# A change to a kernel

A Trainium2 kernel in raw Bass. Each change is traced through the code before it is run; then its result is given, and at the end why.

## The inputs

From the reference program:

~~~python
kernel_name = 'mk_decoder_postln_d1_seqx_r8_b4dd00'
~~~

The reference program's inputs, by name, type and shape:

~~~text
x: float32 [4, 256, 256]
ctx_1024: float32 [4, 256, 128]
L0_attn_wq: float32 [2048, 256]
L0_attn_wk: float32 [2048, 256]
L0_attn_wv: float32 [2048, 256]
L0_attn_wo: float32 [256, 2048]
L0_attn_q_norm_w: float32 [128]
L0_attn_k_norm_w: float32 [128]
L0_attn_rope_cos: float32 [256, 64]
L0_attn_rope_sin: float32 [256, 64]
L0_xattn_in_proj_w: float32 [256, 128]
L0_xattn_conv_w: float32 [256, 4]
L0_xattn_conv_b: float32 [256]
L0_xattn_x_proj_w: float32 [40, 256]
L0_xattn_dt_proj_w: float32 [256, 8]
L0_xattn_dt_proj_b: float32 [256]
L0_xattn_A_log: float32 [256, 16]
L0_xattn_D: float32 [256]
L0_ffn_gate_kernel: float32 [256, 8]
L0_ffn_wi_0: float32 [8, 256, 256]
L0_ffn_wi_1: float32 [8, 256, 256]
L0_ffn_wo: float32 [8, 256, 256]
~~~

## The kernel

This version passes the check below. Parts that the changes do not touch are left out, as marked.

~~~python
from contextlib import ExitStack
import numpy as np
import concourse.bass as bass
from concourse import mybir
ALU = mybir.AluOpType
ACT = mybir.ActivationFunctionType
F32 = mybir.dt.float32
F32R = mybir.dt.float32r
I32 = mybir.dt.int32
ds = bass.ds
P = 128
B, T, D = 4, 256, 256
N = B * T
NT = T // P
KD = D // P
HEADS, DH = 16, 128
G = 4
GROUPS = HEADS // G
GW = G * DH
DM, DI, DS, DC, DR = 128, 256, 16, 4, 8
NC = DI // P
E, M = 8, 256
KM = M // P
CAP = 50.0
RMS_EPS, LN_EPS = 1e-6, 1e-5
CAP_SCALE = DH ** -0.5 / CAP
MAGIC = float(0x5F3759DF)
HI, LO = 0, 1
K, Q, V = 0, 1, 2
FILLS = [(K, 0), (Q, 0), (K, 1), (Q, 1), (V, 0), (V, 1)]
NF = len(FILLS)
K_TURN, O_TURN, Q_TURN, Y_TURN, TURNS, EVACS, FIRST = 0, 2, 4, 6, 7, 6, 4
NEWTON = 3
CHAIN = 3 + 3 * NEWTON
def build(nc, xT, x, wkqv, woT, qw, kw, cosT, sinT, ctxT, in_projT, channels, x_projT,
          dt_projT, gate, experts, out):
    with ExitStack() as ctx:
        def sb(name, shape, dt=F32):
            return ctx.enter_context(nc.sbuf_tensor(name, shape, dt))
        def sem(name):
            return ctx.enter_context(nc.semaphore(name))
        bank = [ctx.enter_context(nc.psum_tensor(f"bank{i}", [P, 512], F32)) for i in range(8)]
# ... lines 43 to 66 left out
        rz = sb("rz", [P, 2, NT])
# ... lines 68 to 76 left out
        cb_s, db_s, dsk_s = chan[:, :, 0], chan[:, :, 1], chan[:, :, 2]
        cw_s, al_s = chan[:, :, 3:3 + DC], chan[:, :, 3 + DC:3 + DC + DS]
        a_s = sb("a_s", [P, NC, DS])
        u_s = sb("u_s", [P, NC, N])
        delta = sb("delta", [P, NC, N])
        du = sb("du", [P, NC, N])
        y_m = sb("y_m", [P, NC, N])
# ... lines 84 to 99 left out
        cwt = sb("cwt", [P, B * NT, E])
        m1 = sb("m1", [P, B * NT])
        m2 = sb("m2", [P, B * NT])
        mr = sb("mr", [P, B * NT])
        w1 = sb("w1", [P, B * NT])
        w2 = sb("w2", [P, B * NT])
        h_odd = sb("h_odd", [P, 2, KM, 512], F32R)
        xT_raw = [o_s[:, :, :].rearrange("p t n -> p (t n)"), oT[:, :, :].rearrange("p h t -> p (h t)")]
        xd_s = pT[:, :, :].rearrange("p a b -> p (a b)")[:, 0:N]
        one_p = xn[:, :, :, :].rearrange("p b t d -> p (b t d)").rearrange("p (c n) -> p c n", c=NC)
        wq_raw = wraw[:, :].rearrange("p (x k n) -> p x k n", x=3, k=KD)
        wq_hl = whl[:, :, :].rearrange("p h (x k n) -> p h x k n", x=3, k=KD)
        wf_raw = wraw[:, :].rearrange("p (s m k n) -> p s m k n", s=2, m=3, k=KD)
# ... lines 113 to 122 left out
        s_wraw = [sem(f"raw_loaded{x}") for x in range(3)]
        s_xn = sem("xn_loaded")
        s_eraw = [sem(f"expert_loaded{p}") for p in range(2)]
        s_const, s_ones = sem("constants_made"), sem("ones_made")
        s_inproj, s_conv, s_u, s_xdbl, s_xds, s_xdhi, s_xdhl = (sem(n) for n in (
            "inproj_done", "conv_tap", "u_ready", "xdbl_done", "xdbl_copied", "xdbl_high", "xdbl_split"))
        s_dt, s_z, s_e, s_w, s_ln, s_drop, s_log1p, s_delta = (sem(n) for n in (
            "dt_done", "z_read", "exp_of_z", "one_plus", "ln_done", "dropped", "log1p_done", "delta_ready"))
        s_du, s_ready, s_tap0 = sem("du_ready"), sem("a_ready"), sem("conv_first_tap")
        s_xhi, s_xsplit, s_fac = sem("x_high"), sem("x_split"), sem("factors")
        s_whi, s_split = sem("w_high"), [sem(f"w_split{x}") for x in range(3)]
        s_proj, s_copied, s_squared, s_stat, s_scaled = (sem(n) for n in (
            "projected", "proj_copied", "squared", "norm_step", "q_scaled"))
        s_turned, s_evac, s_yadd, s_scores, s_tanh, s_exp, s_masked = (sem(n) for n in (
            "turned", "turn_copied", "y_added", "scored", "tanh_done", "exp_done", "masked"))
        s_pv, s_rz, s_onorm = sem("pv_done"), sem("z_inverted"), sem("o_normed")
        s_fcur, s_ystart = sem("score_factors"), sem("y_started")
        s_cur, s_bc, s_bcfree, s_dA, s_dbu, s_scan, s_ysum = (sem(n) for n in (
            "group_columns", "bc_spread", "bc_used", "dA_ready", "dbu_ready", "scanned", "y_summed"))
# ... lines 142 to 148 left out
        def bcast(ap, shape):
            return ap.broadcast_to(shape)
        @block.sync
        def _(sp):
# ... lines 153 to 168 left out
            with sp.Fori(0, GROUPS - 1) as i:
                for x_ in range(3):
                    sp.wait_ge(s_split[x_], i + 1)
                    src = wkqv[ds(i + 1, 1), x_].rearrange("o (k p) n -> p (o k) n", p=P)
                    sp.dma_start(wq_raw[:, x_], src).then_inc(s_wraw[x_], 16)
            sp.wait_ge(s_delta, 2)
            sp.dma_start(xn[:, :, :, :], x.rearrange("(b t p) d -> p b t d", p=P, t=NT)).then_inc(s_xn, 16)
            for x_ in range(3):
# ... lines 177 to 191 left out
        def _(pe):
            def three_pass(dst, pairs):
                for n, (s, m) in enumerate(pairs):
                    pe.matmul(dst, s[HI], m[HI], start=n == 0, stop=False)
                    pe.matmul(dst, s[HI], m[LO], start=False, stop=False)
                    last = pe.matmul(dst, s[LO], m[HI], start=False, stop=n == len(pairs) - 1)
                return last
            def fill(U, b, f, first_of_group=None):
                part, t = FILLS[f]
                if isinstance(U, int) and U == 0:
                    if f >= 2:
                        pe.wait_ge(s_copied, f - 1)
                else:
                    pe.wait_ge(s_copied, U * NF + (f - 1))
                if first_of_group is not None:
                    pe.wait_ge(s_split[part], first_of_group + 1)
                at = b * T + t * P
                pairs = [((xhl[:, HI, k, at:at + P], xhl[:, LO, k, at:at + P]),
                          (wq_hl[:, HI, part, k, :], wq_hl[:, LO, part, k, :])) for k in range(KD)]
                three_pass(proj[f % 2][:, :], pairs).then_inc(s_proj, 1)
            pe.wait_ge(s_inw, 16)
            for half in range(2):
                pe.wait_ge(s_ctx[half], 16)
                for c in range(NC):
                    pe.matmul(bank[2 + 2 * half + c][:, :], in_w[:, c * P:(c + 1) * P],
                              ctx_s[:, half * 512:(half + 1) * 512], start=True, stop=True).then_inc(s_inproj, 1)
            def x_dbl(half):
                pe.wait_ge(s_u, 2 * half + 2)
                pe.wait_ge(s_small, 16 * 2)
                for c in range(NC):
                    last = pe.matmul(bank[6 + half][:, :], xp_w[:, c, :], u_s[:, c, half * 512:(half + 1) * 512],
                                     start=c == 0, stop=c == NC - 1)
                last.then_inc(s_xdbl, 1)
            def dt(half):
                pe.wait_ge(s_xds, half + 1)
                for c in range(NC):
                    pe.matmul(bank[2 + 2 * half + c][:, :], dt_w[:, c * P:(c + 1) * P],
                              xd_s[:, half * 512:(half + 1) * 512], start=True, stop=True).then_inc(s_dt, 1)
            pe.wait_ge(s_xsplit, KD)
            fill(0, 0, 0, 0)
            x_dbl(0)
            dt(0)
            fill(0, 0, 1, 0)
            fill(0, 0, 2)
            fill(0, 0, 3)
            x_dbl(1)
            fill(0, 0, 4, 0)
            dt(1)
            fill(0, 0, 5)
            def turns(n, src):
                for h in range(G):
                    last = pe.transpose(turn[n % 2][:, h * P:(h + 1) * P], src[:, h * DH:(h + 1) * DH], ident[:, :])
                last.then_inc(s_turned, 1)
            def turn_k(V_, t, n):
                pe.wait_ge(s_copied, V_ * NF + (2 * t + 1))
                turns(n, qk[:, 2 * t])
            def turn_q(V_, t, n):
                pe.wait_ge(s_scaled, V_ * 2 + (t + 1))
                turns(n, qk[:, 2 * t + 1])
            def scores(U, h):
                if h == 0:
                    pe.wait_ge(s_evac, U * EVACS + FIRST)
                if h >= 2:
                    pe.wait_ge(s_tanh, U * 4 + (h - 1))
                pe.matmul(score[h % 2][:, 0:T], kT[:, h, 0:P], qT[:, h, :], start=True, stop=True)
                pe.matmul(score[h % 2][:, T:T + P], kT[:, h, P:T], qT[:, h, P:T],
                          start=True, stop=True).then_inc(s_scores, 1)
            def values(U, u, h):
                pe.wait_ge(s_masked, U * 4 + (h + 1))
                if h == 0:
                    pe.wait_ge(s_copied, U * NF + NF)
                else:
                    pe.wait_ge(s_onorm, U * 4 + h)
                W = DH + 1
                pe.matmul(pv_bank[:, 0:W], pT[:, h, 0:P], v_s[:, u % 2, 0, h, :], start=True, stop=True)
                pe.matmul(pv_bank[:, T:T + W], pT[:, h, P:2 * P], v_s[:, u % 2, 0, h, :], start=True, stop=False)
                pe.matmul(pv_bank[:, T:T + W], pT[:, h, 2 * P:3 * P], v_s[:, u % 2, 1, h, :],
                          start=False, stop=True).then_inc(s_pv, 1)
            def spread(U, i, u, j):
                if u == 0 and j == 0:
                    pe.wait_ge(s_cur, i + 1)
                pe.wait_ge(s_bcfree, U * 4 + (j + 1))
                for s in range(2):
                    one_hot = bcast(sel[:, s * G + j:s * G + j + 1], [P, P])
                    for part in (HI, LO):
                        last = pe.matmul(bc_bank[:, s * T:(s + 1) * T], one_hot, xd_hl[:, part, u * T:(u + 1) * T],
                                         start=part == HI, stop=part == LO)
                last.then_inc(s_bc, 1)
            def turn_o(U, t, n):
                if t == 0:
                    pe.wait_ge(s_onorm, U * 4 + G)
                turns(n, o_s[:, t])
            def project_out(i, n):
                for t in range(NT):
                    for h in range(G):
                        w = wo_s[:, ds(i * G + h, 1), :].rearrange("p o n -> p (o n)")
                        last = pe.matmul(turn[n % 2][:, t * D:(t + 1) * D], oT[:, h, t * P:(t + 1) * P], w,
                                         start=h == 0, stop=h == G - 1)
                last.then_inc(s_turned, 1)
            def unit(i, u, after, after2):
                U = i * B + u
                first, second = (i + 1 if u == B - 1 else None), (i + 1 if u == B - 2 else None)
                n0 = TURNS * u
                evacs = U * EVACS + FIRST
                def ahead(f):
                    if f >= 2 and after:
                        fill(U + 1, (u + 1) % B, f, first if f == 4 else None)
                    if f < 2 and after2:
                        if f == 0 and u == 0:
                            pe.wait_ge(s_xsplit, 2 * KD)
                        fill(U + 2, (u + 2) % B, f, second)
                spread(U, i, u, 0)
                scores(U, 0)
                scores(U, 1)
                ahead(2)
                scores(U, 2)
                values(U, u, 0)
                ahead(3)
                spread(U, i, u, 1)
                scores(U, 3)
                values(U, u, 1)
                ahead(4)
                values(U, u, 2)
                if after:
                    pe.wait_ge(s_evac, evacs)
                    turn_k(U + 1, 0, n0 + K_TURN)
                    pe.wait_ge(s_yadd, U + 1)
                    turn_k(U + 1, 1, n0 + K_TURN + 1)
                ahead(5)
                values(U, u, 3)
                spread(U, i, u, 2)
                ahead(0)
                if after:
                    pe.wait_ge(s_evac, evacs + (K_TURN + 1))
                    turn_o(U, 0, n0 + O_TURN)
                    pe.wait_ge(s_evac, evacs + (K_TURN + 2))
                    turn_o(U, 1, n0 + O_TURN + 1)
                else:
                    turn_o(U, 0, n0)
                    pe.wait_ge(s_yadd, U + 1)
                    turn_o(U, 1, n0 + 1)
                ahead(1)
                if after:
                    for t in range(NT):
                        pe.wait_ge(s_evac, evacs + (O_TURN + t + 1))
                        turn_q(U + 1, t, n0 + Q_TURN + t)
                spread(U, i, u, 3)
                if after:
                    pe.wait_ge(s_evac, evacs + (Q_TURN + 1))
                    project_out(i, n0 + Y_TURN)
                else:
                    pe.wait_ge(s_evac, evacs + 2)
                    project_out(i, n0 + 2)
# ... lines 345 to 382 left out
            def hidden(S, e, slot, half):
                if half == 0:
                    pe.wait_ge(s_esplit, e + 1)
                for m in range(KM):
                    if not (isinstance(S, int) and S == 0):
                        pe.wait_ge(s_h, S * 2 + (m - 1))
                    for w, s_done in ((0, s_h0), (1, s_h1)):
                        pairs = [((wf_hl[:, HI, slot, w, k, m * P:(m + 1) * P], wf_hl[:, LO, slot, w, k, m * P:(m + 1) * P]),
                                  (xhl[:, HI, k, half * 512:(half + 1) * 512], xhl[:, LO, k, half * 512:(half + 1) * 512]))
                                 for k in range(KD)]
                        three_pass(bank[2 * m + w][:, :], pairs).then_inc(s_done, 1)
            def down(S, slot, par):
                pe.wait_ge(s_hlo, S * 2 + 2)
                for r in range(2):
                    pe.wait_ge(s_outfree, S * 2 + (r + 1))
                    for t in range(2):
                        at = (2 * r + t) * P
                        pairs = [((h_hl[par][:, HI, m, at:at + P], h_hl[par][:, LO, m, at:at + P]),
                                  (wf_hl[:, HI, slot, 2, m, :], wf_hl[:, LO, slot, 2, m, :])) for m in range(KM)]
                        last = three_pass(bank[4 + r][:, t * D:(t + 1) * D], pairs)
                    last.then_inc(s_out, 1)
            pe.wait_ge(s_x2hl, B)
            hidden(0, 0, 0, 0)
            def experts_pair(i, last_pair):
                for q in range(4):
                    S = i * 4 + q
                    if not (last_pair and q == 3):
                        nq = (q + 1) % 4
                        e = i * 2 + ((q + 1) // 2)
                        hidden(S + 1, e, nq // 2, nq % 2)
                    down(S, q // 2, q % 2)
# ... lines 414 to 417 left out
        def _(act):
            def copy_proj(U, par, f):
                part, t = FILLS[f]
                act.wait_ge(s_proj, U * NF + (f + 1))
                if part == V:
                    act.activation(v_s[:, par, t, :, 0:DH], proj[f % 2][:, :].rearrange("p (h d) -> p h d", h=G),
                                   ACT.Copy).then_inc(s_copied, 1)
                else:
                    if not (isinstance(U, int) and U == 0):
                        act.wait_ge(s_squared, U * 4 + (f - 3))
                    act.activation(qk[:, f, :], proj[f % 2][:, :], ACT.Copy).then_inc(s_copied, 1)
            for k in range(KD):
                act.dma_start(xT_raw[k], xT[k * P:(k + 1) * P, :]).then_inc(s_x, 16)
            for x_ in range(3):
                act.dma_start(wq_raw[:, x_], wkqv[0, x_].rearrange("(k p) n -> p k n", p=P)).then_inc(s_wraw[x_], 16)
            def high_x(half):
                for k in range(KD):
                    act.activation(xhl[:, HI, k, half * 512:(half + 1) * 512], xT_raw[k][:, half * 512:(half + 1) * 512],
                                   ACT.Copy).then_inc(s_xhi, 1)
            def high_w(part):
                act.wait_ge(s_wraw[part], 16)
                act.activation(wq_hl[:, HI, part], wq_raw[:, part], ACT.Copy).then_inc(s_whi, 1)
            def silu_u(half):
                for c in range(NC):
                    act.wait_ge(s_conv, half * (DC - 1) * NC + (DC - 2) * NC + c + 1)
                    act.activation(u_s[:, c, half * 512:(half + 1) * 512], y_m[:, c, half * 512:(half + 1) * 512],
                                   ACT.Silu, bias=cb_s[:, c:c + 1]).then_inc(s_u, 1)
            def copy_xdbl(half):
                act.wait_ge(s_xdbl, half + 1)
                act.activation(xd_s[:, half * 512:(half + 1) * 512], bank[6 + half][:, :], ACT.Copy).then_inc(s_xds, 1)
            def read_z(half):
                at = slice(half * 512, (half + 1) * 512)
                for c in range(NC):
                    z = bank[2 + 2 * half + c][:, :]
                    act.wait_ge(s_dt, 2 * half + c + 1)
                    act.activation(du[:, c, at], z, ACT.Abs, bias=db_s[:, c:c + 1])
                    last = act.activation(y_m[:, c, at], z, ACT.Relu, bias=db_s[:, c:c + 1])
                last.then_inc(s_z, 1)
            def exp_z(half):
                at = slice(half * 512, (half + 1) * 512)
                act.wait_ge(s_z, half + 1)
                act.activation(delta[:, :, at], du[:, :, at], ACT.Exp, scale=-1.0).then_inc(s_e, 1)
            def ln_z(half):
                at = slice(half * 512, (half + 1) * 512)
                act.wait_ge(s_w, half + 1)
                act.wait_ge(s_e, half + 1)
                act.activation(du[:, :, at], one_p[:, :, at], ACT.Ln).then_inc(s_ln, 1)
            def first_tap(half):
                for c in range(NC):
                    act.wait_ge(s_inproj, 2 * half + c + 1)
                    act.activation(y_m[:, c, half * 512:(half + 1) * 512], bank[2 + 2 * half + c][:, :], ACT.Copy,
                                   scale=cw_s[:, c, DC - 1:DC]).then_inc(s_tap0, 1)
            act.wait_ge(s_chan, 16)
            first_tap(0)
            act.wait_ge(s_x, 16 * KD)
            high_x(0)
            high_w(K)
            first_tap(1)
            high_w(Q)
            high_x(1)
            high_w(V)
            silu_u(0)
            copy_proj(0, 0, 0)
            copy_xdbl(0)
            read_z(0)
            silu_u(1)
            copy_proj(0, 0, 1)
            exp_z(0)
            act.activation(a_s[:, :, :], al_s[:, :, :], ACT.Exp).then_inc(s_ready, 1)
            copy_proj(0, 0, 2)
            copy_proj(0, 0, 3)
            copy_xdbl(1)
            ln_z(0)
            copy_proj(0, 0, 4)
            read_z(1)
            exp_z(1)
            copy_proj(0, 0, 5)
            def turned(n, count):
                act.wait_ge(s_turned, count + 1)
                return turn[n % 2][:, :].rearrange("p (h t) -> p h t", h=G)
            def copy_turned(dst, t, n, count):
                act.activation(dst[:, :, t * P:(t + 1) * P], turned(n, count), ACT.Copy).then_inc(s_evac, 1)
            def copy_k(t, n, count):
                src = turned(n, count)
                for h in range(G):
                    last = act.activation(kT[:, h, t * P:(t + 1) * P], src[:, h, :], ACT.Copy, scale=f_cur[:, h:h + 1])
                last.then_inc(s_evac, 1)
            def softcap(U, u, h):
                act.wait_ge(s_scores, U * 4 + (h + 1))
                act.activation(pT[:, h, 0:T], score[h % 2][:, 0:T], ACT.Tanh, scale=rs[:, u % 2, 0, h:h + 1])
                act.activation(pT[:, h, T:T + P], score[h % 2][:, T:T + P], ACT.Tanh,
                               scale=rs[:, u % 2, 2, h:h + 1]).then_inc(s_tanh, 1)
            def exps(U, h):
                act.wait_ge(s_tanh, U * 4 + (h + 1))
                act.activation(pT[:, h, :], pT[:, h, :], ACT.Exp, scale=CAP).then_inc(s_exp, 1)
            def decay(U, u, j):
                if u == 2 and j == 0:
                    act.wait_ge(s_delta, 2)
                act.wait_ge(s_scan, U * 4 + (j + 1))
                for c in range(NC):
                    last = act.activation(dA[:, j % 2, c, :], delta[:, c, u * T:(u + 1) * T], ACT.Exp,
                                          scale=a_cur[:, c, j:j + 1])
                last.then_inc(s_dA, 1)
            def unit(i, u, after, after2):
                U = i * B + u
                n0, count = TURNS * u, U * TURNS + FIRST
                def ahead(f):
                    if f >= 2 and after:
                        copy_proj(U + 1, (u + 1) % 2, f)
                    if f < 2 and after2:
                        copy_proj(U + 2, u % 2, f)
                softcap(U, u, 0)
                exps(U, 0)
                softcap(U, u, 1)
                exps(U, 1)
                ahead(2)
                softcap(U, u, 2)
                exps(U, 2)
                ahead(3)
                decay(U, u, 1)
                softcap(U, u, 3)
                exps(U, 3)
                ahead(4)
                if after:
                    if u == B - 1:
                        act.wait_ge(s_fcur, i + 2)
                    copy_k(0, n0 + K_TURN, count + K_TURN)
                    copy_k(1, n0 + K_TURN + 1, count + (K_TURN + 1))
                decay(U, u, 2)
                ahead(5)
                decay(U, u, 3)
                ahead(0)
                for t in range(NT):
                    k = (O_TURN if after else 0) + t
                    copy_turned(oT, t, n0 + k, count + k)
                if after:
                    for t in range(NT):
                        copy_turned(qT, t, n0 + Q_TURN + t, count + (Q_TURN + t))
                ahead(1)
                if after:
                    if u == B - 1:
                        act.wait_ge(s_cur, i + 2)
                    decay(U + 1, (u + 1) % B, 0)
            act.wait_ge(s_fcur, 1)
            for t in range(NT):
                copy_k(t, t, t)
            ln_z(1)
            copy_proj(1, 1, 0)
            for t in range(NT):
                copy_turned(qT, t, t, NT + t)
            copy_proj(1, 1, 1)
            act.wait_ge(s_delta, 1)
            act.wait_ge(s_cur, 1)
            decay(0, 0, 0)
# ... lines 572 to 576 left out
            for b in range(B):
                act.wait_ge(s_mid, b + 1)
                act.activation(tanh_s[:, b], y_acc[:, b], ACT.Tanh, scale=0.5).then_inc(s_tanh, 1)
            for b in range(B):
                act.wait_ge(s_x2T, b + 1)
                act.activation(x2T[:, :, b * T:(b + 1) * T], bank[b % 4][:, :].rearrange("p (k t) -> p k t", k=KD),
                               ACT.Copy).then_inc(s_x2c, 1)
            act.wait_ge(s_ge, 1)
            act.activation(w1[:, :], m2[:, :], ACT.Exp).then_inc(s_ge, 1)
            def silu(S, m):
                act.wait_ge(s_h0, S * 2 + (m + 1))
                act.activation(sg[:, m, :], bank[2 * m][:, :], ACT.Silu).then_inc(s_sg, 1)
            def high(S, par, m):
                act.wait_ge(s_h, S * 2 + (m + 1))
                act.activation(h_hl[par][:, HI, m, :], h32[:, par, m, :], ACT.Copy).then_inc(s_hhi, 1)
            def step(S, par):
                silu(S, 0)
                silu(S, 1)
                high(S, par, 0)
                high(S, par, 1)
# ... lines 597 to 600 left out
        def _(dve):
            dve.memset(xp_w[:, :, :], 0.0)
            dve.memset(dt_w[:, :], 0.0).then_inc(s_zeroed, 1)
            dve.memset(rz[:, :, :], 0.0).then_inc(s_scan, 2)
            dve.wait_ge(s_chan, 16)
            for half in range(2):
                for tap in range(1, DC):
                    for c in range(NC):
# ... lines 609 to 612 left out
                        if tap == 1:
                            dve.wait_ge(s_tap0, n + 1)
                        else:
                            dve.wait_ge(s_conv, half * (DC - 1) * NC + (tap - 2) * NC + c + 1)
                        dve.scalar_tensor_tensor(out=acc, in0=src, scalar=w, in1=acc, op0=ALU.mult,
                                                 op1=ALU.add).then_inc(s_conv, 1)
            def split_high(i, part):
                dve.wait_ge(s_wraw[part], i * 16 + 16)
                dve.tensor_copy(wq_hl[:, HI, part], wq_raw[:, part]).then_inc(s_whi, 1)
            def split(i, part):
                split_high(i, part)
                dve.wait_ge(s_whi, i * 3 + (part + 1))
                dve.tensor_tensor(wq_hl[:, LO, part], wq_raw[:, part], wq_hl[:, HI, part].bitcast(F32),
                                  ALU.subtract).then_inc(s_split[part], 1)
            dve.wait_ge(s_tab, 96)
            dve.tensor_tensor(cos_s[:, :], cos_s[:, :], cos_s[:, :], ALU.mult)
# ... lines 629 to 632 left out
            dve.tensor_scalar(f_s[:, :], f_s[:, :], norm_w[:, 0:1], norm_w[:, 1:2], ALU.mult, ALU.mult).then_inc(s_fac, 1)
            def squares_of(U, x_):
                dve.wait_ge(s_copied, U * NF + (x_ + 1))
                if not (isinstance(U, int) and U == 0 and x_ == 0):
                    dve.wait_ge(s_squared, U * 4 + x_)
                for h in range(G):
                    col = qk[:, x_, h * DH:(h + 1) * DH]
                    last = dve.tensor_tensor_reduce(squares[:, h * DH:(h + 1) * DH], col, col, 1.0, 0.0, ALU.mult, ALU.add, ss[:, x_, h:h + 1])
                last.then_inc(s_squared, 1)
# ... lines 642 to 655 left out
            def norm_factors(U, par):
                c2 = CAP_SCALE ** 2
                def first():
                    dve.wait_ge(s_squared, U * 4 + 4)
                    dve.tensor_scalar(nx[:, 1::2, :], ss[:, 1::2, :], 1.0 / DH, RMS_EPS, ALU.mult, ALU.add)
                    return dve.tensor_scalar(nx[:, 0::2, :], ss[:, 0::2, :], 1.0 / (DH * c2), RMS_EPS / c2, ALU.mult, ALU.add)
                return chain_steps(nx[:, :, :], ny[:, :, :], nt[:, :, :], first, rs[:, par], s_stat, U * CHAIN)
            def run(steps, n=CHAIN):
                for _ in range(n):
                    next(steps, None)
            def one_plus(half):
                at = slice(half * 512, (half + 1) * 512)
                dve.wait_ge(s_e, half + 1)
                dve.tensor_scalar(one_p[:, :, at], delta[:, :, at], 1.0, None, ALU.add).then_inc(s_w, 1)
            def make_delta(half):
                at = slice(half * 512, (half + 1) * 512)
                dve.wait_ge(s_ln, half + 1)
                for c in range(NC):
                    last = dve.scalar_tensor_tensor(out=one_p[:, c, at], in0=one_p[:, c, at], scalar=-1.0, in1=delta[:, c, at],
                                                    op0=ALU.add, op1=ALU.subtract)
                last.then_inc(s_drop, 1)
                yield
                dve.wait_ge(s_drop, half + 1)
                dve.tensor_tensor(du[:, :, at], du[:, :, at], one_p[:, :, at], ALU.subtract).then_inc(s_log1p, 1)
                yield
                dve.wait_ge(s_log1p, half + 1)
                dve.tensor_tensor(delta[:, :, at], du[:, :, at], y_m[:, :, at], ALU.add).then_inc(s_delta, 1)
                yield
                dve.wait_ge(s_delta, half + 1)
                dve.tensor_tensor(du[:, :, at], delta[:, :, at], u_s[:, :, at], ALU.mult).then_inc(s_du, 1)
                yield
            def split_xdbl(half):
                at = slice(half * 512, (half + 1) * 512)
                dve.wait_ge(s_xds, half + 1)
                dve.tensor_copy(xd_hl[:, HI, at], xd_s[:, at]).then_inc(s_xdhi, 1)
                dve.wait_ge(s_xdhi, half + 1)
                dve.tensor_tensor(xd_hl[:, LO, at], xd_s[:, at], xd_hl[:, HI, at].bitcast(F32), ALU.subtract).then_inc(s_xdhl, 1)
            nf0 = norm_factors(0, 0)
            d0, d1 = make_delta(0), make_delta(1)
            split_xdbl(0)
            squares_of(0, 0)
            one_plus(0)
            squares_of(0, 1)
            dve.wait_ge(s_ready, 1)
            dve.tensor_scalar(a_s[:, :, :], a_s[:, :, :], -1.0, None, ALU.mult).then_inc(s_ready, 1)
            squares_of(0, 2)
            squares_of(0, 3)
            run(nf0, 1)
            run(d0, 1)
            run(nf0, 1)
            run(d0, 1)
            run(nf0, 1)
            split_xdbl(1)
            run(nf0, 1)
            dve.memset(rz[:, :, :], 0.0).then_inc(s_bcfree, 1)
            run(nf0, 1)
            run(d0, 1)
            run(nf0, 1)
            one_plus(1)
            run(nf0, 1)
            run(d0, 1)
            run(nf0)
            dve.wait_ge(s_ready, 2)
            dve.wait_ge(s_const, 1)
            def group_columns(i):
                for s in range(2):
                    dve.tensor_scalar(sel[:, s * G:(s + 1) * G], ident[:, ds(i * G + (DR + s * DS), G)], 1.0, None, ALU.mult)
                dve.tensor_scalar(a_cur[:, :, :], a_s[:, :, ds(i * G, G)], 1.0, None, ALU.mult).then_inc(s_cur, 1)
            def bx(ap):
                return bcast(ap.rearrange("p (o t) -> p o t", o=1), [P, NC, T])
            def scan_in(U, u, j):
                dve.wait_ge(s_bc, U * 4 + (j + 1))
                dve.wait_ge(s_ysum, U * 4 + (j + 1))
                dve.tensor_tensor(hb[:, j % 2], du[:, :, u * T:(u + 1) * T], bx(bc_bank[:, 0:T]), ALU.mult).then_inc(s_dbu, 1)
            def scan(U, j):
                dve.wait_ge(s_dbu, U * 4 + (j + 1))
                dve.wait_ge(s_dA, U * 4 + (j + 1))
                for c in range(NC):
                    last = dve.tensor_tensor_scan(hb[:, j % 2, c, :], dA[:, j % 2, c, :], hb[:, j % 2, c, :], 0.0,
                                                  ALU.mult, ALU.add)
                last.then_inc(s_scan, 1)
            def scan_out(U, j):
                dve.wait_ge(s_scan, U * 4 + (j + 3))
                dve.tensor_tensor(hb[:, j % 2], hb[:, j % 2], bx(bc_bank[:, T:2 * T]), ALU.mult).then_inc(s_bcfree, 1)
            def invert_z(U, h):
                dve.wait_ge(s_pv, U * 4 + (h + 1))
                z = pv_bank[:, :].rearrange("p (t c) -> p t c", t=NT)[:, :, DH:DH + 1]
                dve.reciprocal(rz[:, h % 2, :].rearrange("p (t o) -> p t o", o=1), z).then_inc(s_rz, 1)
            def norm_o(U, h):
                dve.wait_ge(s_rz, U * 4 + (h + 1))
                o = pv_bank[:, :].rearrange("p (t c) -> p t c", t=NT)[:, :, 0:DH]
                dve.tensor_tensor(o_s[:, :, h * DH:(h + 1) * DH], o,
                                  bcast(rz[:, h % 2, :].rearrange("p (t o) -> p t o", o=1), [P, NT, DH]), ALU.mult).then_inc(s_onorm, 1)
            def unit(i, u, after, after2, splits):
                U = i * B + u
                nf = norm_factors(U + 1, (u + 1) % 2) if after else iter(())
                def ahead(f):
                    if f >= 2 and after:
                        squares_of(U + 1, f)
                    if f < 2 and after2:
                        squares_of(U + 2, f)
                def weights(part, at):
                    if splits and u == B - 2:
                        dve.wait_ge(s_copied, (U + 1) * NF + at)
                        if part == Q:
                            split(i + 1, part)
                        else:
                            split_high(i + 1, part)
                scan_in(U, u, 0)
                scan(U, 0)
                if splits and u == B - 1:
                    dve.wait_ge(s_evac, U * EVACS + FIRST)
                    dve.tensor_scalar(f_cur[:, :], f_s[:, ds(i * G + G, G)], 1.0, None, ALU.mult).then_inc(s_fcur, 1)
                scan_out(U, 0)
                invert_z(U, 0)
                ahead(2)
                norm_o(U, 0)
                weights(K, 3)
                ahead(3)
                invert_z(U, 1)
                run(nf, 1)
                norm_o(U, 1)
                run(nf, 1)
                scan_in(U, u, 1)
                run(nf, 1)
                scan(U, 1)
                run(nf, 1)
                invert_z(U, 2)
                run(nf, 1)
                norm_o(U, 2)
                scan_out(U, 1)
                run(nf, 5)
                invert_z(U, 3)
                run(nf, 1)
                norm_o(U, 3)
                weights(Q, 4)
                run(nf, 1)
                scan_in(U, u, 2)
                run(nf)
                scan(U, 2)
                scan_out(U, 2)
                ahead(0)
                scan_in(U, u, 3)
                scan(U, 3)
                if splits and u == B - 1:
                    group_columns(i + 1)
                scan_out(U, 3)
                weights(V, 6)
                ahead(1)
                n_y = TURNS * u + (Y_TURN if after else 2)
                dve.wait_ge(s_turned, U * TURNS + (FIRST + (Y_TURN if after else 2) + 1))
                dve.tensor_tensor(y_acc[:, u].rearrange("p t d -> p (t d)"), y_acc[:, u].rearrange("p t d -> p (t d)"),
                                  turn[n_y % 2][:, :], ALU.add).then_inc(s_yadd, 1)
            group_columns(0)
            dve.wait_ge(s_fac, 3)
            dve.tensor_scalar(f_cur[:, :], f_s[:, 0:G], 1.0, None, ALU.mult).then_inc(s_fcur, 1)
            squares_of(1, 0)
            run(d1, 4)
            for c in range(NC):
                last = dve.tensor_scalar(y_m[:, c, 512:N], u_s[:, c, 512:N], dsk_s[:, c:c + 1], None, ALU.mult)
            last.then_inc(s_ystart, 1)
            squares_of(1, 1)
            dve.wait_ge(s_du, 2)
            with dve.Fori(0, GROUPS - 1) as i:
                for u in range(B):
                    unit(i, u, True, True, True)
            for u in range(B):
                unit(GROUPS - 1, u, u < B - 1, u < B - 2, False)
            own = [0]
            def mark(ins):
                own[0] += 1
                ins.then_inc(s_own, 1)
            def seen():
                dve.wait_ge(s_own, own[0])
            def inverse_std(lo, hi):
                n = slice(lo, hi)
                at = own[0]
                steps = chain_steps(lx[:, n], ln_r[:, n], lt[:, n],
                                    lambda: dve.tensor_scalar(lx[:, n], mv[:, n, 1], LN_EPS, None, ALU.add),
                                    ln_r[:, n], s_own, at)
                run(steps)
                own[0] += CHAIN
            def layer_norm(buf, tiles):
                for n in tiles:
                    last = dve.bn_stats(bn[:, n, :], buf[:, n // NT, n % NT, :])
                mark(last)
                seen()
                for n in tiles:
                    last = dve.bn_aggr(mv[:, n, :], bn[:, n, :])
                mark(last)
                seen()
                inverse_std(tiles[0], tiles[-1] + 1)
                seen()
            def normalise(buf, n):
                t = buf[:, n // NT, n % NT, :]
                return dve.tensor_scalar(t, t, mv[:, n, 0:1], ln_r[:, n:n + 1], ALU.subtract, ALU.mult)
# ... lines 852 to 859 left out
            for b in range(B):
                normalise(y_acc, 2 * b)
                normalise(y_acc, 2 * b + 1).then_inc(s_mid, 1)
            dve.wait_ge(s_ysum, GROUPS * B * 4 + 2)
            for b in range(B):
                dve.wait_ge(s_tanh, GROUPS * B * 4 + b + 1)
# ... lines 866 to 885 left out
            def split_expert(e_plus, p, times):
                dve.wait_ge(s_eraw[p], times * 16)
                dve.tensor_copy(wf_hl[:, HI, p], wf_raw[:, p]).then_inc(s_ehi, 1)
                dve.wait_ge(s_ehi, e_plus)
                dve.tensor_tensor(wf_hl[:, LO, p], wf_raw[:, p], wf_hl[:, HI, p].bitcast(F32), ALU.subtract).then_inc(s_esplit, 1)
# ... lines 891 to 896 left out
            NTL = B * NT
            def wide(col):
                return bcast(col[:, :].rearrange("p (n o) -> p n o", o=1), [P, NTL, E])
            rank_w = bcast(rank[:, :].rearrange("p (o e) -> p o e", o=1), [P, NTL, E])
            AX = mybir.AxisListType.X
            def do(ins):
                mark(ins)
                seen()
# ... lines 905 to 926 left out
            def make_h(S, par, m):
                dve.wait_ge(s_sg, S * 2 + (m + 1))
                dve.wait_ge(s_h1, S * 2 + (m + 1))
                dve.tensor_tensor(h32[:, par, m, :], sg[:, m, :], bank[2 * m + 1][:, :], ALU.mult).then_inc(s_h, 1)
            def low(S, par, m):
                dve.wait_ge(s_hhi, S * 2 + (m + 1))
                dve.tensor_tensor(h_hl[par][:, LO, m, :], h32[:, par, m, :], h_hl[par][:, HI, m, :].bitcast(F32),
                                  ALU.subtract).then_inc(s_hlo, 1)
            def add_out(S, half, e):
                for r in range(2):
                    dve.wait_ge(s_out, S * 2 + (r + 1))
                    for t in range(2):
                        n = half * 4 + 2 * r + t
                        acc = xn[:, n // NT, n % NT, :]
                        w = cwt[:, n, ds(e, 1)]
                        last = dve.scalar_tensor_tensor(out=acc, in0=bank[4 + r][:, t * D:(t + 1) * D], scalar=w, in1=acc,
                                                        op0=ALU.mult, op1=ALU.add)
                    last.then_inc(s_outfree, 1)
            def make(S, par):
                make_h(S, par, 0)
                make_h(S, par, 1)
                low(S, par, 0)
                low(S, par, 1)
            make(0, 0)
            def experts_pair(i, last_pair):
                for q in range(4):
                    S = i * 4 + q
                    if not (last_pair and q == 3):
                        make(S + 1, (q + 1) % 2)
                    add_out(S, q % 2, i * 2 + q // 2)
                    if q % 2 == 1 and not last_pair:
                        p = q // 2
                        split_expert(i * 2 + (3 + p), p, i + 2)
# ... lines 960 to 971 left out
        def _(pool):
            pool.memset(y_acc[:, :, :, :], 0.0).then_inc(s_yadd, 1)
            pool.memset(ident[:, :], 0.0)
            pool.memset(causal[:, :], 1.0)
            pool.memset(v_s[:, :, :, :, DH:DH + 1], 1.0).then_inc(s_ones, 1)
            pool.wait_ge(s_ones, 1)
            pool.affine_select(out=causal[:, :], in_=causal[:, :], compare_op=ALU.is_ge, fill=0.0, base=0,
                               pattern=[[1, P]], channel_multiplier=-1)
            pool.affine_select(out=ident[:, :], in_=ident[:, :], compare_op=ALU.not_equal, fill=1.0, base=0,
                               pattern=[[-1, P]], channel_multiplier=1).then_inc(s_const, 1)
            pool.wait_ge(s_const, 1)
            def scale_q(U, par, t):
                pool.wait_ge(s_stat, U * CHAIN + CHAIN)
                q = qk[:, 2 * t + 1, :].rearrange("p (h d) -> p h d", h=G)
                f = rs[:, par, 2 * t + 1, :].rearrange("p (h o) -> p h o", o=1)
                pool.tensor_tensor(q, q, bcast(f, [P, G, DH]), ALU.mult).then_inc(s_scaled, 1)
            def mask(U, h):
                pool.wait_ge(s_exp, U * 4 + (h + 1))
                d = pT[:, h, :].rearrange("p (k t) -> p k t", k=3)[:, 0:3:2, :]
                pool.tensor_tensor(d, d, bcast(causal[:, :].rearrange("p (o t) -> p o t", o=1), [P, 2, P]),
                                   ALU.mult).then_inc(s_masked, 1)
            def sum_y(U, u, j):
                pool.wait_ge(s_bcfree, U * 4 + (j + 2))
                pool.wait_ge(s_ysum, U * 4 + (j + 2))
                if u == 2 and j == 0:
                    pool.wait_ge(s_ystart, 1)
                y = y_m[:, :, u * T:(u + 1) * T]
                pool.tensor_tensor(y, y, hb[:, j % 2], ALU.add).then_inc(s_ysum, 1)
            def split_low(i, part):
                pool.wait_ge(s_whi, i * 3 + (part + 1))
                pool.tensor_tensor(wq_hl[:, LO, part], wq_raw[:, part], wq_hl[:, HI, part].bitcast(F32),
                                   ALU.subtract).then_inc(s_split[part], 1)
            def low_x(half):
                for k in range(KD):
                    at = slice(half * 512, (half + 1) * 512)
                    pool.wait_ge(s_xhi, KD * half + k + 1)
                    pool.tensor_tensor(xhl[:, LO, k, at], xT_raw[k][:, at], xhl[:, HI, k, at].bitcast(F32),
                                       ALU.subtract).then_inc(s_xsplit, 1)
            low_x(0)
            split_low(0, K)
            split_low(0, Q)
            split_low(0, V)
            low_x(1)
            scale_q(0, 0, 0)
            scale_q(0, 0, 1)
            pool.wait_ge(s_delta, 1)
            for c in range(NC):
                last = pool.tensor_scalar(y_m[:, c, 0:512], u_s[:, c, 0:512], dsk_s[:, c:c + 1], None, ALU.mult)
            last.then_inc(s_ysum, 2)
            def unit(i, u, more, splits):
                U = i * B + u
                mask(U, 0)
                mask(U, 1)
                sum_y(U, u, 0)
                mask(U, 2)
                mask(U, 3)
                if splits and u == B - 2:
                    split_low(i + 1, K)
                sum_y(U, u, 1)
                if more:
                    scale_q(U + 1, (u + 1) % 2, 0)
                    scale_q(U + 1, (u + 1) % 2, 1)
                sum_y(U, u, 2)
                sum_y(U, u, 3)
                if splits and u == B - 2:
                    split_low(i + 1, V)
# ... lines 1038 to 1042 left out
def kernel(**inputs):
# ... lines 1044 to 1047 left out
    def grouped(w, permute):
        w = w.reshape(GROUPS, G, DH, D)
        if permute:
            w = w[:, :, halves, :]
        return w.transpose(0, 3, 1, 2).reshape(GROUPS, D, GW)
# ... lines 1053 to 1073 left out
    for name, v in arrays.items():
        v = np.ascontiguousarray(v)
        feeds[f"in_{name}"] = v
        args.append(nc.dram_tensor(f"in_{name}", v.shape, mybir.dt.from_np(v.dtype), kind="ExternalInput").ap())
    out = nc.dram_tensor("out", (N, D), F32, kind="ExternalOutput").ap()
# ... lines 1079 to 1082 left out
~~~

## The check

Each version is built for the chip and then run in the instruction-level simulator with its race detector on. The run must end, and the outputs must be finite and agree with the reference within bounds. A version can fail by a data race, a semaphore race, a deadlock, NaN or inf, wrong values, a read of memory that it has not written, or a refusal by the build. The simulator fills memory that was never written with NaN and refuses most reads of bytes that still belong to an earlier tile. The race detector takes semaphore waits and drains, with what follows from them, as order. Queue order serves between TensorE's matmuls and transposes, except in the row-tile case below; on another engine it does not order a compute instruction's write after an earlier compute instruction's read, whatever the distance. It also counts as data races, when nothing orders them, two engines on one PSUM bank and 32-partition quadrant, reads included; two matmuls from different row tiles of one tiling mode into one bank and quadrant; and two Pool instructions in which different Q7 cores both read or both write the same 16 partitions, the cores being counted from each operand's start partition. A wait on an engine's compute instruction covers its earlier compute instructions. Most reads of SBUF or PSUM bytes last written under another tensor's name are refused, padding included.

## Change 1, to the kernel above

~~~diff
--- before.py
+++ after.py
@@ -103,6 +103,7 @@
         mr = sb("mr", [P, B * NT])
         w1 = sb("w1", [P, B * NT])
         w2 = sb("w2", [P, B * NT])
+        pool_mark = sb("pool_mark", [P, 1])
         h_odd = sb("h_odd", [P, 2, KM, 512], F32R)
         xT_raw = [o_s[:, :, :].rearrange("p t n -> p (t n)"), oT[:, :, :].rearrange("p h t -> p (h t)")]
         xd_s = pT[:, :, :].rearrange("p a b -> p (a b)")[:, 0:N]
@@ -126,9 +127,10 @@
         s_const, s_ones = sem("constants_made"), sem("ones_made")
         s_inproj, s_conv, s_u, s_xdbl, s_xds, s_xdhi, s_xdhl = (sem(n) for n in (
             "inproj_done", "conv_tap", "u_ready", "xdbl_done", "xdbl_copied", "xdbl_high", "xdbl_split"))
-        s_dt, s_z, s_e, s_w, s_ln, s_drop, s_log1p, s_delta = (sem(n) for n in (
-            "dt_done", "z_read", "exp_of_z", "one_plus", "ln_done", "dropped", "log1p_done", "delta_ready"))
-        s_du, s_ready, s_tap0 = sem("du_ready"), sem("a_ready"), sem("conv_first_tap")
+        s_dt, s_z, s_e, s_w, s_ln, s_drop, s_delta = (sem(n) for n in (
+            "dt_done", "z_read", "exp_of_z", "one_plus", "ln_done", "dropped", "delta_ready"))
+        s_log1p, s_du = ([sem(f"{n}{half}") for half in range(2)] for n in ("log1p_done", "du_ready"))
+        s_ready, s_tap0 = sem("a_ready"), sem("conv_first_tap")
         s_xhi, s_xsplit, s_fac = sem("x_high"), sem("x_split"), sem("factors")
         s_whi, s_split = sem("w_high"), [sem(f"w_split{x}") for x in range(3)]
         s_proj, s_copied, s_squared, s_stat, s_scaled = (sem(n) for n in (
@@ -230,13 +232,13 @@
             pe.wait_ge(s_xsplit, KD)
             fill(0, 0, 0, 0)
             x_dbl(0)
+            x_dbl(1)
+            fill(0, 0, 1, 0)
             dt(0)
-            fill(0, 0, 1, 0)
             fill(0, 0, 2)
+            dt(1)
             fill(0, 0, 3)
-            x_dbl(1)
             fill(0, 0, 4, 0)
-            dt(1)
             fill(0, 0, 5)
             def turns(n, src):
                 for h in range(G):
@@ -462,36 +464,38 @@
                 act.wait_ge(s_w, half + 1)
                 act.wait_ge(s_e, half + 1)
                 act.activation(du[:, :, at], one_p[:, :, at], ACT.Ln).then_inc(s_ln, 1)
-            def first_tap(half):
-                for c in range(NC):
-                    act.wait_ge(s_inproj, 2 * half + c + 1)
-                    act.activation(y_m[:, c, half * 512:(half + 1) * 512], bank[2 + 2 * half + c][:, :], ACT.Copy,
-                                   scale=cw_s[:, c, DC - 1:DC]).then_inc(s_tap0, 1)
+            def first_tap(half, c):
+                act.wait_ge(s_inproj, 2 * half + c + 1)
+                act.activation(y_m[:, c, half * 512:(half + 1) * 512], bank[2 + 2 * half + c][:, :], ACT.Copy,
+                               scale=cw_s[:, c, DC - 1:DC]).then_inc(s_tap0, 1)
             act.wait_ge(s_chan, 16)
-            first_tap(0)
+            first_tap(0, 0)
             act.wait_ge(s_x, 16 * KD)
             high_x(0)
+            first_tap(0, 1)
             high_w(K)
-            first_tap(1)
+            for c in range(NC):
+                first_tap(1, c)
             high_w(Q)
+            silu_u(0)
             high_x(1)
             high_w(V)
-            silu_u(0)
             copy_proj(0, 0, 0)
+            silu_u(1)
             copy_xdbl(0)
+            copy_xdbl(1)
+            copy_proj(0, 0, 1)
             read_z(0)
-            silu_u(1)
-            copy_proj(0, 0, 1)
+            copy_proj(0, 0, 2)
             exp_z(0)
             act.activation(a_s[:, :, :], al_s[:, :, :], ACT.Exp).then_inc(s_ready, 1)
-            copy_proj(0, 0, 2)
             copy_proj(0, 0, 3)
-            copy_xdbl(1)
-            ln_z(0)
+            read_z(1)
             copy_proj(0, 0, 4)
-            read_z(1)
             exp_z(1)
             copy_proj(0, 0, 5)
+            ln_z(0)
+            ln_z(1)
             def turned(n, count):
                 act.wait_ge(s_turned, count + 1)
                 return turn[n % 2][:, :].rearrange("p (h t) -> p h t", h=G)
@@ -561,7 +565,6 @@
             act.wait_ge(s_fcur, 1)
             for t in range(NT):
                 copy_k(t, t, t)
-            ln_z(1)
             copy_proj(1, 1, 0)
             for t in range(NT):
                 copy_turned(qT, t, t, NT + t)
@@ -675,15 +678,24 @@
                                                     op0=ALU.add, op1=ALU.subtract)
                 last.then_inc(s_drop, 1)
                 yield
-                dve.wait_ge(s_drop, half + 1)
-                dve.tensor_tensor(du[:, :, at], du[:, :, at], one_p[:, :, at], ALU.subtract).then_inc(s_log1p, 1)
-                yield
-                dve.wait_ge(s_log1p, half + 1)
+                if half == 0:
+                    dve.wait_ge(s_drop, 1)
+                    dve.tensor_tensor(du[:, :, at], du[:, :, at], one_p[:, :, at], ALU.subtract).then_inc(s_log1p[0], 1)
+                    yield
+                dve.wait_ge(s_log1p[half], 1)
                 dve.tensor_tensor(delta[:, :, at], du[:, :, at], y_m[:, :, at], ALU.add).then_inc(s_delta, 1)
                 yield
+                if half == 1:
+                    return
+                dve.wait_ge(s_delta, 1)
+                dve.tensor_tensor(du[:, :, at], delta[:, :, at], u_s[:, :, at], ALU.mult).then_inc(s_du[0], 1)
+                yield
+            def start_y(half):
+                at = slice(half * 512, (half + 1) * 512)
                 dve.wait_ge(s_delta, half + 1)
-                dve.tensor_tensor(du[:, :, at], delta[:, :, at], u_s[:, :, at], ALU.mult).then_inc(s_du, 1)
-                yield
+                for c in range(NC):
+                    last = dve.tensor_scalar(y_m[:, c, at], u_s[:, c, at], dsk_s[:, c:c + 1], None, ALU.mult)
+                last.then_inc(s_ystart, 1)
             def split_xdbl(half):
                 at = slice(half * 512, (half + 1) * 512)
                 dve.wait_ge(s_xds, half + 1)
@@ -691,32 +703,6 @@
                 dve.wait_ge(s_xdhi, half + 1)
                 dve.tensor_tensor(xd_hl[:, LO, at], xd_s[:, at], xd_hl[:, HI, at].bitcast(F32), ALU.subtract).then_inc(s_xdhl, 1)
             nf0 = norm_factors(0, 0)
-            d0, d1 = make_delta(0), make_delta(1)
-            split_xdbl(0)
-            squares_of(0, 0)
-            one_plus(0)
-            squares_of(0, 1)
-            dve.wait_ge(s_ready, 1)
-            dve.tensor_scalar(a_s[:, :, :], a_s[:, :, :], -1.0, None, ALU.mult).then_inc(s_ready, 1)
-            squares_of(0, 2)
-            squares_of(0, 3)
-            run(nf0, 1)
-            run(d0, 1)
-            run(nf0, 1)
-            run(d0, 1)
-            run(nf0, 1)
-            split_xdbl(1)
-            run(nf0, 1)
-            dve.memset(rz[:, :, :], 0.0).then_inc(s_bcfree, 1)
-            run(nf0, 1)
-            run(d0, 1)
-            run(nf0, 1)
-            one_plus(1)
-            run(nf0, 1)
-            run(d0, 1)
-            run(nf0)
-            dve.wait_ge(s_ready, 2)
-            dve.wait_ge(s_const, 1)
             def group_columns(i):
                 for s in range(2):
                     dve.tensor_scalar(sel[:, s * G:(s + 1) * G], ident[:, ds(i * G + (DR + s * DS), G)], 1.0, None, ALU.mult)
@@ -724,6 +710,8 @@
             def bx(ap):
                 return bcast(ap.rearrange("p (o t) -> p o t", o=1), [P, NC, T])
             def scan_in(U, u, j):
+                if u == 2 and j == 0:
+                    dve.wait_ge(s_du[1], 1)
                 dve.wait_ge(s_bc, U * 4 + (j + 1))
                 dve.wait_ge(s_ysum, U * 4 + (j + 1))
                 dve.tensor_tensor(hb[:, j % 2], du[:, :, u * T:(u + 1) * T], bx(bc_bank[:, 0:T]), ALU.mult).then_inc(s_dbu, 1)
@@ -806,16 +794,37 @@
                 dve.wait_ge(s_turned, U * TURNS + (FIRST + (Y_TURN if after else 2) + 1))
                 dve.tensor_tensor(y_acc[:, u].rearrange("p t d -> p (t d)"), y_acc[:, u].rearrange("p t d -> p (t d)"),
                                   turn[n_y % 2][:, :], ALU.add).then_inc(s_yadd, 1)
-            group_columns(0)
             dve.wait_ge(s_fac, 3)
             dve.tensor_scalar(f_cur[:, :], f_s[:, 0:G], 1.0, None, ALU.mult).then_inc(s_fcur, 1)
+            d0, d1 = make_delta(0), make_delta(1)
+            squares_of(0, 0)
+            split_xdbl(0)
+            split_xdbl(1)
+            dve.memset(rz[:, :, :], 0.0).then_inc(s_bcfree, 1)
+            squares_of(0, 1)
+            squares_of(0, 2)
+            one_plus(0)
+            dve.wait_ge(s_ready, 1)
+            dve.tensor_scalar(a_s[:, :, :], a_s[:, :, :], -1.0, None, ALU.mult).then_inc(s_ready, 1)
+            squares_of(0, 3)
+            run(nf0, 7)
+            one_plus(1)
+            run(nf0, 1)
+            dve.wait_ge(s_ready, 2)
+            dve.wait_ge(s_const, 1)
+            group_columns(0)
+            run(nf0, 2)
+            run(d0, 1)
+            run(nf0)
+            run(d1, 1)
+            run(d0, 1)
             squares_of(1, 0)
-            run(d1, 4)
-            for c in range(NC):
-                last = dve.tensor_scalar(y_m[:, c, 512:N], u_s[:, c, 512:N], dsk_s[:, c:c + 1], None, ALU.mult)
-            last.then_inc(s_ystart, 1)
+            run(d0, 1)
+            start_y(0)
+            run(d0, 1)
+            run(d1, 1)
+            start_y(1)
             squares_of(1, 1)
-            dve.wait_ge(s_du, 2)
             with dve.Fori(0, GROUPS - 1) as i:
                 for u in range(B):
                     unit(i, u, True, True, True)
@@ -993,8 +1002,8 @@
             def sum_y(U, u, j):
                 pool.wait_ge(s_bcfree, U * 4 + (j + 2))
                 pool.wait_ge(s_ysum, U * 4 + (j + 2))
-                if u == 2 and j == 0:
-                    pool.wait_ge(s_ystart, 1)
+                if u % 2 == 0 and j == 0:
+                    pool.wait_ge(s_ystart, u // 2 + 1)
                 y = y_m[:, :, u * T:(u + 1) * T]
                 pool.tensor_tensor(y, y, hb[:, j % 2], ALU.add).then_inc(s_ysum, 1)
             def split_low(i, part):
@@ -1014,10 +1023,12 @@
             low_x(1)
             scale_q(0, 0, 0)
             scale_q(0, 0, 1)
-            pool.wait_ge(s_delta, 1)
-            for c in range(NC):
-                last = pool.tensor_scalar(y_m[:, c, 0:512], u_s[:, c, 0:512], dsk_s[:, c:c + 1], None, ALU.mult)
-            last.then_inc(s_ysum, 2)
+            at = slice(512, N)
+            pool.wait_ge(s_drop, 2)
+            pool.tensor_tensor(du[:, :, at], du[:, :, at], one_p[:, :, at], ALU.subtract).then_inc(s_log1p[1], 1)
+            pool.memset(pool_mark[:, :], 0.0).then_inc(s_ysum, 2)
+            pool.wait_ge(s_delta, 2)
+            pool.tensor_tensor(du[:, :, at], delta[:, :, at], u_s[:, :, at], ALU.mult).then_inc(s_du[1], 1)
             def unit(i, u, more, splits):
                 U = i * B + u
                 mask(U, 0)
~~~

### Trace

1. The diff, hunk by hunk.
- New SBUF tensor `pool_mark` [P, 1].
- `s_log1p` and `s_du` become two-element lists, one semaphore per half.
- PE: `x_dbl(1)` moves ahead of fill 1; `dt(0)` comes after fill 1, `dt(1)` after fill 2.
- ACT: `first_tap` goes per (half, c); `silu_u`, `copy_xdbl`, `read_z` move; both `ln_z` follow `copy_proj(0, 0, 5)`.
- DVE `make_delta`: half 1 loses the log1p subtract and the `du` multiply; `start_y(half)` is new.
- DVE startup is reordered after the definitions, `f_cur` first; `scan_in` gains a wait on `s_du[1]`; the wait on `s_du` 2 goes.
- Pool: `sum_y` waits on `s_ystart` at u = 0 and u = 2. The first-half `y_m` start becomes a subtract, a memset of `pool_mark` that adds 2 to `s_ysum`, and a multiply.

2. Does the new PE and ACT startup order make progress? ACT runs `first_tap(0,0)`, `high_x(0)`, `first_tap(0,1)`, `high_w(K)`, both half-1 taps, `high_w(Q)`, `silu_u(0)`, `high_x(1)`, `high_w(V)`. `s_tap0` still counts (0,0),(0,1),(1,0),(1,1), and `s_whi` still K,Q,V. `silu_u(0)` needs only the DVE convolution. Fill 0 gives `s_proj` 1, `copy_proj(0,0,0)` passes, `silu_u(1)` takes `s_u` to 4, and `x_dbl(1)` (`2 * half + 2` = 4) passes. `copy_xdbl` of both halves follows; fill 1 needs no `s_copied`. `dt(0)` needs `s_xds` 1, fill 2 `s_copied` 1, `dt(1)` `s_xds` 2, fill 3 `s_copied` 2, fill 4 three, fill 5 four. `read_z(0)` sits after copy 1, `read_z(1)` after copy 3 with `s_dt` at 4. No cycle.

3. PSUM: may a moved `dt` meet an old reader of banks 2 to 5? Their readers are `first_tap`, and possibly the convolution, whose `src` line is left out. `dt(half)` waits on `s_xds`, behind `s_xdbl`, behind `s_u`, behind `s_conv`; all those readers precede it. Later use of banks 2 to 5 by `turn` and `score`: the bank assignment is left out. `read_z(1)` now precedes `copy_proj(0,0,4)` where it used to precede copy 5, so any wait that covered it still does. `read_z(0)` moves behind copy 1 but ahead of copy 2, and fill 5 waits for `s_copied` 4 before anything after it. Banks 6 and 7 are read by `copy_xdbl`; `spread` waits `s_bcfree` 1, from the `rz` memset still placed after `split_xdbl(1)`, which waits `s_xds` 2.

4. ACT reuses `y_m`: `silu_u` reads, `read_z` writes the same half. Queue order does not serve for write after read, but `s_u` → `s_xdbl` → `s_xds` → `s_dt` does, in both halves. `ln_z` overwrites `du` read by `exp_z`; `act.wait_ge(s_e, half + 1)` is there.

5. DVE startup. `s_fac` 3 is incremented in lines partly left out, the last printed just above on the same engine. Then `squares_of(0,0)` at `s_copied` 1, both splits at `s_xds` 1 and 2, squares 1 and 2 at `s_copied` 2 and 3, `one_plus(0)` at `s_e` 1, square 3 at 4, seven chain steps, `one_plus(1)` at `s_e` 2. None needs `ln_z`, so ACT's `ln_z(0)` and `ln_z(1)` get `s_w` 1 and 2. `chain_steps` is left out; `run` counts 7 + 1 + 2 + the rest against CHAIN = 3 + 9 = 12, so `s_stat` reaches 12 before `run(d1, 1)`.

6. `f_cur` now precedes `split_xdbl`. Did `s_fcur` 1 order the split's read of `xd_s` (an alias of `pT`) before `softcap` writes `pT`? It did, and no longer does. Another path exists: PE's `spread(0,0,0,0)` waits `s_cur` 1 before `scores`, and `group_columns(0)` follows both splits on DVE; `softcap` waits `s_scores`. ACT itself also waits `s_cur` 1 before the decay. The order survives.

7. The deltas by count. `run(d0,1)`: `s_drop` 1. `run(d1,1)` waits `s_ln` 2: `s_drop` 2. `run(d0,1)` waits `s_drop` 1, both increments from DVE in sequence, and gives `s_log1p[0]`. `squares_of(1,0)` waits `s_copied` 7, from `copy_proj(1,1,0)`; the PE's lines there are left out, yet fill needs `s_copied` 5 and a query turn needs `s_scaled`. `run(d0,1)`: `s_delta` 1. `start_y(0)` waits that, so the read of `y_m` is done before it overwrites. `run(d0,1)`: `s_du[0]`. `run(d1,1)` waits `s_log1p[1]`: `s_delta` 2. `start_y(1)` waits that. The `return` in d1 is never reached.

8. Pool side. `scale_q` waits `s_stat` 12, met before `s_drop` 2. `pool.wait_ge(s_drop, 2)` covers `one_p` half 1 from DVE and, through `s_ln` 2, `du` from ACT. Subtract in place, `s_log1p[1]`; `pool.wait_ge(s_delta, 2)` then orders the multiply's overwrite of `du` after DVE's read and after Pool's own subtract. Operands are fp32 SBUF, [P, 2, 512], partition 0 throughout, legal for Pool. Pool needs nothing from the DVE unit loop before this, so no deadlock.

9. Is `du` half 0 read without a wait, now that `s_du` 2 is gone and nobody waits `s_du[0]`? The Trainium skill's Vector page warns that the automatic DRAIN after every DVE op does not make a same-engine read after a write safe. The `du` multiply comes before the d1 delta on DVE, and `start_y(1)` waits `s_delta` 2, which that later instruction raises; a wait covers earlier instructions. `scan_in(0,0,0)` is therefore ordered. Half 1 is Pool's: `if u == 2 and j == 0` waits `s_du[1]` 1, first trip at U = 2; u = 3 follows it, and trips i = 1, 2, 3 are satisfied at once.

10. `s_ysum`: 2 from the memset, as earlier. `scan_in` U = 0: j = 0 needs 1, j = 1 needs 2, j = 2 needs 3 (one `sum_y`). `sum_y` j = 0 needs `s_bcfree` 2, `s_ysum` 2. The count no longer orders `y_m`; `pool.wait_ge(s_ystart, u // 2 + 1)` asks 1 at u = 0 and 2 at u = 2, after `start_y(0)` and `start_y(1)`. Final total GROUPS·B·4 + 2 is unchanged.

11. The `xn` load aliases `one_p` and waits `s_delta` 2. Pool's read of half 1 ends at `s_log1p[1]`, which the d1 delta awaited; DVE's read of half 0 is earlier on DVE. Closed. ACT's decay waits `s_delta` 1, then 2 at u = 2, both from DVE alone. `rz`: the second memset follows the first with `s_conv` waits between.

12. `pool_mark` is written, never read; growth is a few bytes, the total cannot be formed. Two more semaphores are few against the 256 on the core, of which some are reserved. The list unpacking is sound.

13. No fault was found. The riskiest new access is `scan_in`'s read of `du`, closed by `s_delta` 2 within `start_y(1)` for half 0 and by `dve.wait_ge(s_du[1], 1)` for half 1. What remains open lies in the lines left out: bank names, `chain_steps`, the PE's first turns. The forecast is that the version passes.

Verdict before the run: it passes the check (chance of passing: 87 in 100).

### Result

The version passed the check.

## Why change 1 passed

A near version failed with a semaphore race:

~~~text
SemaphoreRace: DVE (I-3020) waits for semaphore $130 log1p_done >= 1, which can be met by DVE (I-3012) (incremented it to 1) and also by Pool (I-4693) (incremented it to 2): on hardware the wait may pass after either.
~~~

From that version to this one:

~~~diff
--- before.py
+++ after.py
@@ -128,7 +128,8 @@
         s_inproj, s_conv, s_u, s_xdbl, s_xds, s_xdhi, s_xdhl = (sem(n) for n in (
             "inproj_done", "conv_tap", "u_ready", "xdbl_done", "xdbl_copied", "xdbl_high", "xdbl_split"))
-        s_dt, s_z, s_e, s_w, s_ln, s_drop, s_log1p, s_delta = (sem(n) for n in (
-            "dt_done", "z_read", "exp_of_z", "one_plus", "ln_done", "dropped", "log1p_done", "delta_ready"))
-        s_du, s_ready, s_tap0 = sem("du_ready"), sem("a_ready"), sem("conv_first_tap")
+        s_dt, s_z, s_e, s_w, s_ln, s_drop, s_delta = (sem(n) for n in (
+            "dt_done", "z_read", "exp_of_z", "one_plus", "ln_done", "dropped", "delta_ready"))
+        s_log1p, s_du = ([sem(f"{n}{half}") for half in range(2)] for n in ("log1p_done", "du_ready"))
+        s_ready, s_tap0 = sem("a_ready"), sem("conv_first_tap")
         s_xhi, s_xsplit, s_fac = sem("x_high"), sem("x_split"), sem("factors")
         s_whi, s_split = sem("w_high"), [sem(f"w_split{x}") for x in range(3)]
@@ -680,7 +681,7 @@
                 if half == 0:
                     dve.wait_ge(s_drop, 1)
-                    dve.tensor_tensor(du[:, :, at], du[:, :, at], one_p[:, :, at], ALU.subtract).then_inc(s_log1p, 1)
+                    dve.tensor_tensor(du[:, :, at], du[:, :, at], one_p[:, :, at], ALU.subtract).then_inc(s_log1p[0], 1)
                     yield
-                dve.wait_ge(s_log1p, half + 1)
+                dve.wait_ge(s_log1p[half], 1)
                 dve.tensor_tensor(delta[:, :, at], du[:, :, at], y_m[:, :, at], ALU.add).then_inc(s_delta, 1)
                 yield
@@ -688,5 +689,5 @@
                     return
                 dve.wait_ge(s_delta, 1)
-                dve.tensor_tensor(du[:, :, at], delta[:, :, at], u_s[:, :, at], ALU.mult).then_inc(s_du, 1)
+                dve.tensor_tensor(du[:, :, at], delta[:, :, at], u_s[:, :, at], ALU.mult).then_inc(s_du[0], 1)
                 yield
             def start_y(half):
@@ -711,5 +712,5 @@
             def scan_in(U, u, j):
                 if u == 2 and j == 0:
-                    dve.wait_ge(s_du, 2)
+                    dve.wait_ge(s_du[1], 1)
                 dve.wait_ge(s_bc, U * 4 + (j + 1))
                 dve.wait_ge(s_ysum, U * 4 + (j + 1))
@@ -1025,8 +1026,8 @@
             at = slice(512, N)
             pool.wait_ge(s_drop, 2)
-            pool.tensor_tensor(du[:, :, at], du[:, :, at], one_p[:, :, at], ALU.subtract).then_inc(s_log1p, 1)
+            pool.tensor_tensor(du[:, :, at], du[:, :, at], one_p[:, :, at], ALU.subtract).then_inc(s_log1p[1], 1)
             pool.memset(pool_mark[:, :], 0.0).then_inc(s_ysum, 2)
             pool.wait_ge(s_delta, 2)
-            pool.tensor_tensor(du[:, :, at], delta[:, :, at], u_s[:, :, at], ALU.mult).then_inc(s_du, 1)
+            pool.tensor_tensor(du[:, :, at], delta[:, :, at], u_s[:, :, at], ALU.mult).then_inc(s_du[1], 1)
             def unit(i, u, more, splits):
                 U = i * B + u
~~~

The place most easily broken is the handoff of the second half of `du` between DVE and Pool. The change moves that half's log1p subtract and its multiply by `u_s` to Pool, while DVE keeps the first half's. Two engines now raise what used to be one counter.

In the near version both raised a single `s_log1p`, and DVE waited `dve.wait_ge(s_log1p, half + 1)`. The message names the wait for `log1p_done >= 1`, which DVE's own increment or Pool's can meet: Pool's subtract waits only `s_drop` 2, and nothing orders it after DVE's first-half subtract. So the first-half `delta` add could start on Pool's increment, which does not show `du`'s first half rewritten.

Here `s_log1p[half]` has one incrementer per half, and `dve.wait_ge(s_log1p[half], 1)` can be met only by the right subtract. `s_du` is split likewise, so `dve.wait_ge(s_du[1], 1)` at u = 2 means Pool's multiply alone. The deciding rule, that a wait must not be satisfiable by different unordered sets of increments, comes from the message and the check. The other new counts hold: `s_drop`, `s_delta` and `s_ystart` are raised by DVE alone, and `s_ysum` still starts with 2, from Pool's memset.

The trace in hindsight. The forecast was right. Steps 7 to 9 carried it: they follow each half's own semaphore, though no step asks why `s_log1p` is split, where a shared counter is the fault the near version shows; step 1 only records the split. The near version's message names no race on `s_du`: its wait there was for 2, which needs both increments.

Steps 3, 5 and 7 rest partly on left-out lines: the bank names and the convolution's `src`, `chain_steps` and `s_fac`, and the PE's first turns. The pass settles those doubts for the simulator's run; a run on the chip is not shown.

To carry over. When part of a per-half computation moves to another engine, check that each semaphore both engines would raise is split, or that each increment a wait does not count is ordered after that wait or after the increments it counts.
